# Shorter tail schedule for node-block finishing: closing times, per-block stage lags, emission order and row-split stores

A Trainium2 kernel in Tile, reviewed for correctness before it was run.

## The reference

~~~python
import numpy as np
import jax
import jax.numpy as jnp
def _softmax(x, axis=-1):
    return jax.nn.softmax(x, axis=axis)
def _gelu(x):
    return jax.nn.gelu(x, approximate=True)
def _silu(x):
    return jax.nn.silu(x)
def _sigmoid(x):
    return jax.nn.sigmoid(x)
def _layernorm(x, axis=-1, eps=1e-05):
    m = jnp.mean(x, axis=axis, keepdims=True)
    v = jnp.var(x, axis=axis, keepdims=True)
    return (x - m) / jnp.sqrt(v + eps)
def _scatter_add(tgt, idx, src, axis=0):
    return tgt.at[idx].add(src)
def _segment_sum(src, seg, n):
    return jax.ops.segment_sum(src, seg, n)
kernel_name = 'mk_gnn_resnorm_d2_gnn_r8_920a73'
def setup_inputs(seed: int=0):
    np.random.seed(seed)
    _w = jnp.asarray
    def _rec_inputs():
        import jax
        import jax.numpy as jnp
        _gk = jax.random.key(seed)
        x = -1.686e-05 + 1 * jax.random.normal(jax.random.fold_in(_gk, 1), (6250, 160), jnp.float32)
        src = jax.random.randint(jax.random.fold_in(_gk, 2), (200000,), 0, 6250, jnp.int32)
        dst = jnp.minimum((6250 * jax.random.uniform(jax.random.fold_in(_gk, 3), (200000,)) ** 2.0).astype(jnp.int32), 49999)
        _o = jnp.argsort(dst, stable=True)
        src = src[_o]
        dst = dst[_o]
        edge_attr_10 = jax.random.uniform(jax.random.fold_in(_gk, 12), (200000, 10), jnp.float32, 0.0, 1)
        edge_attr_4 = -0.000107899 + 1.00008 * jax.random.normal(jax.random.fold_in(_gk, 13), (200000, 4), jnp.float32)
        node_vec1 = jax.random.uniform(jax.random.fold_in(_gk, 15), (6250, 1), jnp.float32, 0.0, 1)
        return (x, src, dst, edge_attr_10, edge_attr_4, node_vec1)
    x, src, dst, edge_attr_10, edge_attr_4, node_vec1 = _rec_inputs()
    def _L0_gnn_setup():
        import jax, jax.numpy as jnp
        import numpy as np
        N, E = (6250, 100000)
        MUL0, MUL1 = (64, 32)
        D = MUL0 + 3 * MUL1
        INV3 = float(1.0 / np.sqrt(3.0))
        INV6 = float(1.0 / np.sqrt(6.0))
        C0 = float(1.0 / np.sqrt(MUL0 + MUL1))
        C1 = float(np.sqrt(3.0 / (MUL0 + 2 * MUL1)))
        LIN_S = float(1.0 / np.sqrt(MUL0))
        LIN_V = float(1.0 / np.sqrt(MUL1))
        key = jax.random.key(seed)
        ks = jax.random.split(key, 10)
        x = jax.random.normal(ks[0], (N, D), dtype=jnp.float32)
        sh = jax.random.normal(ks[1], (E, 4), dtype=jnp.float32)
        edge_index = jax.random.randint(ks[2], (2, E), 0, N, dtype=jnp.int64)
        W1 = jax.random.normal(ks[3], (MUL0, MUL0), dtype=jnp.float32)
        W2 = jax.random.normal(ks[4], (MUL1, MUL0), dtype=jnp.float32)
        W3 = jax.random.normal(ks[5], (MUL0, MUL1), dtype=jnp.float32)
        W4 = jax.random.normal(ks[6], (MUL1, MUL1), dtype=jnp.float32)
        W5 = jax.random.normal(ks[7], (MUL1, MUL1), dtype=jnp.float32)
        Ws = jax.random.normal(ks[8], (MUL0, MUL0), dtype=jnp.float32)
        Wv = jax.random.normal(ks[9], (MUL1, MUL1), dtype=jnp.float32)
        return {'x': x, 'sh': sh, 'W1': W1, 'W2': W2, 'W3': W3, 'W4': W4, 'W5': W5, 'Ws': Ws, 'Wv': Wv, 'edge_index': edge_index}
    _L0_gnn_all = _L0_gnn_setup()
    _L0_gnn_in = {k: v for k, v in _L0_gnn_all.items() if k in ('W1', 'W2', 'W3', 'W4', 'W5', 'Ws', 'Wv')}
    del _L0_gnn_all
    def _L1_gnn_setup():
        import jax, jax.numpy as jnp
        import numpy as np
        N_NODES = 6250
        N_EDGES = 100000
        MUL0, MUL1 = (64, 32)
        N_BASIS, N_RADIAL = (10, 100)
        W_NUMEL = 192
        NUM_NEIGHBORS = 16.0
        INV_SQRT3 = np.float32(1.0 / np.sqrt(3.0))
        RELU_GAIN = np.float32(np.sqrt(2.0))
        FAN_L2 = np.float32(np.sqrt(MUL0 + MUL1))
        def _fctp_scalar_attr(x0, x1, a, W0, W1):
            o0 = x0 @ W0 * a * (1.0 / np.sqrt(W0.shape[0]))
            o1 = jnp.einsum('nud,uw->nwd', x1, W1) * a[..., None] * (1.0 / np.sqrt(W1.shape[0]))
            return (o0, o1)
        key = jax.random.key(seed)
        ks = jax.random.split(key, 16)
        return {'node_input': jax.random.normal(ks[0], (N_NODES, MUL0 + 3 * MUL1), jnp.float32), 'node_attr': jnp.ones((N_NODES, 1), jnp.float32), 'edge_attr': jax.random.normal(ks[1], (N_EDGES, 4), jnp.float32), 'edge_length_embedded': jax.random.uniform(ks[2], (N_EDGES, N_BASIS), dtype=jnp.float32), 'W_si0': jax.random.normal(ks[3], (MUL0, MUL0), jnp.float32), 'W_si1': jax.random.normal(ks[4], (MUL1, MUL1), jnp.float32), 'W_l1_0': jax.random.normal(ks[5], (MUL0, MUL0), jnp.float32), 'W_l1_1': jax.random.normal(ks[6], (MUL1, MUL1), jnp.float32), 'W_l2_00': jax.random.normal(ks[7], (MUL0, MUL0), jnp.float32), 'W_l2_10': jax.random.normal(ks[8], (MUL1, MUL0), jnp.float32), 'W_l2_01': jax.random.normal(ks[9], (MUL0, MUL1), jnp.float32), 'W_l2_11': jax.random.normal(ks[10], (MUL1, MUL1), jnp.float32), 'W_fc1': jax.random.normal(ks[11], (N_BASIS, N_RADIAL), jnp.float32), 'W_fc2': jax.random.normal(ks[12], (N_RADIAL, W_NUMEL), jnp.float32), 'edge_src': jax.random.randint(ks[13], (N_EDGES,), 0, N_NODES), 'edge_dst': jax.random.randint(ks[14], (N_EDGES,), 0, N_NODES)}
    _L1_gnn_all = _L1_gnn_setup()
    _L1_gnn_in = {k: v for k, v in _L1_gnn_all.items() if k in ('W_si0', 'W_si1', 'W_l1_0', 'W_l1_1', 'W_l2_00', 'W_l2_10', 'W_l2_01', 'W_l2_11', 'W_fc1', 'W_fc2')}
    del _L1_gnn_all
    return {'x': x, 'src': src, 'dst': dst, 'edge_attr_10': edge_attr_10, 'edge_attr_4': edge_attr_4, 'node_vec1': node_vec1, 'L0_gnn_W1': _L0_gnn_in['W1'], 'L0_gnn_W2': _L0_gnn_in['W2'], 'L0_gnn_W3': _L0_gnn_in['W3'], 'L0_gnn_W4': _L0_gnn_in['W4'], 'L0_gnn_W5': _L0_gnn_in['W5'], 'L0_gnn_Ws': _L0_gnn_in['Ws'], 'L0_gnn_Wv': _L0_gnn_in['Wv'], 'L1_gnn_W_si0': _L1_gnn_in['W_si0'], 'L1_gnn_W_si1': _L1_gnn_in['W_si1'], 'L1_gnn_W_l1_0': _L1_gnn_in['W_l1_0'], 'L1_gnn_W_l1_1': _L1_gnn_in['W_l1_1'], 'L1_gnn_W_l2_00': _L1_gnn_in['W_l2_00'], 'L1_gnn_W_l2_10': _L1_gnn_in['W_l2_10'], 'L1_gnn_W_l2_01': _L1_gnn_in['W_l2_01'], 'L1_gnn_W_l2_11': _L1_gnn_in['W_l2_11'], 'L1_gnn_W_fc1': _L1_gnn_in['W_fc1'], 'L1_gnn_W_fc2': _L1_gnn_in['W_fc2']}
def reference(x, src, dst, edge_attr_10, edge_attr_4, node_vec1, L0_gnn_W1, L0_gnn_W2, L0_gnn_W3, L0_gnn_W4, L0_gnn_W5, L0_gnn_Ws, L0_gnn_Wv, L1_gnn_W_si0, L1_gnn_W_si1, L1_gnn_W_l1_0, L1_gnn_W_l1_1, L1_gnn_W_l2_00, L1_gnn_W_l2_10, L1_gnn_W_l2_01, L1_gnn_W_l2_11, L1_gnn_W_fc1, L1_gnn_W_fc2):
    import jax
    import jax.numpy as jnp
    def _L0_gnn_ref(x, sh, W1, W2, W3, W4, W5, Ws, Wv, edge_index):
        import jax, jax.numpy as jnp
        import numpy as np
        N, E = (6250, 100000)
        MUL0, MUL1 = (64, 32)
        D = MUL0 + 3 * MUL1
        INV3 = float(1.0 / np.sqrt(3.0))
        INV6 = float(1.0 / np.sqrt(6.0))
        C0 = float(1.0 / np.sqrt(MUL0 + MUL1))
        C1 = float(np.sqrt(3.0 / (MUL0 + 2 * MUL1)))
        LIN_S = float(1.0 / np.sqrt(MUL0))
        LIN_V = float(1.0 / np.sqrt(MUL1))
        n = x.shape[0]
        src, dst = (edge_index[0], edge_index[1])
        s = x[:, :MUL0]
        v = x[:, MUL0:].reshape(n, MUL1, 3)
        ss, vv = (s[src], v[src])
        e0 = sh[:, 0:1]
        e1 = sh[:, 1:4]
        dot = jnp.einsum('eui,ei->eu', vv, e1)
        out0 = C0 * (ss * e0 @ W1 + dot * INV3 @ W2)
        p3 = (ss @ W3)[:, :, None] * e1[:, None, :] * INV3
        p4 = jnp.einsum('eui,uw->ewi', vv * e0[:, :, None], W4) * INV3
        p5 = jnp.einsum('eui,uw->ewi', jnp.cross(vv, e1[:, None, :]), W5) * INV6
        out1 = C1 * (p3 + p4 + p5)
        m = jnp.concatenate([out0, out1.reshape(-1, 3 * MUL1)], axis=1)
        m_agg = jax.ops.segment_sum(m, dst, num_segments=n)
        hs = m_agg[:, :MUL0] @ Ws * LIN_S
        hv = jnp.einsum('nui,uw->nwi', m_agg[:, MUL0:].reshape(n, MUL1, 3), Wv) * LIN_V
        h = jnp.concatenate([hs, hv.reshape(n, 3 * MUL1)], axis=1)
        return x + jax.nn.relu(h)
    def _L1_gnn_ref(node_input, node_attr, edge_src, edge_dst, edge_attr, edge_length_embedded, W_si0, W_si1, W_l1_0, W_l1_1, W_l2_00, W_l2_10, W_l2_01, W_l2_11, W_fc1, W_fc2):
        import jax, jax.numpy as jnp
        import numpy as np
        N_NODES = 6250
        N_EDGES = 100000
        MUL0, MUL1 = (64, 32)
        N_BASIS, N_RADIAL = (10, 100)
        W_NUMEL = 192
        NUM_NEIGHBORS = 16.0
        INV_SQRT3 = np.float32(1.0 / np.sqrt(3.0))
        RELU_GAIN = np.float32(np.sqrt(2.0))
        FAN_L2 = np.float32(np.sqrt(MUL0 + MUL1))
        def _fctp_scalar_attr(x0, x1, a, W0, W1):
            o0 = x0 @ W0 * a * (1.0 / np.sqrt(W0.shape[0]))
            o1 = jnp.einsum('nud,uw->nwd', x1, W1) * a[..., None] * (1.0 / np.sqrt(W1.shape[0]))
            return (o0, o1)
        N = node_input.shape[0]
        x0 = node_input[:, :MUL0]
        x1 = node_input[:, MUL0:].reshape(N, MUL1, 3)
        a = node_attr
        h = jax.nn.relu(edge_length_embedded @ W_fc1 * (1.0 / np.sqrt(N_BASIS))) * RELU_GAIN
        w = h @ W_fc2 * (1.0 / np.sqrt(N_RADIAL))
        w0, w1, w2, w3 = (w[:, :64], w[:, 64:128], w[:, 128:160], w[:, 160:192])
        si0, si1 = _fctp_scalar_attr(x0, x1, a, W_si0, W_si1)
        l0, l1 = _fctp_scalar_attr(x0, x1, a, W_l1_0, W_l1_1)
        y0 = l0[edge_src]
        y1 = l1[edge_src]
        e0 = edge_attr[:, :1]
        e1 = edge_attr[:, 1:4]
        m0 = w0 * y0 * e0
        m1 = (w1 * y0)[:, :, None] * e1[:, None, :]
        m2 = (w2 * e0)[:, :, None] * y1
        m3 = w3 * jnp.einsum('eud,ed->eu', y1, e1) * INV_SQRT3
        inv = np.float32(1.0 / np.sqrt(NUM_NEIGHBORS))
        s0 = jax.ops.segment_sum(m0, edge_dst, num_segments=N) * inv
        s1 = jax.ops.segment_sum(m1, edge_dst, num_segments=N) * inv
        s2 = jax.ops.segment_sum(m2, edge_dst, num_segments=N) * inv
        s3 = jax.ops.segment_sum(m3, edge_dst, num_segments=N) * inv
        o0 = (s0 @ W_l2_00 + s3 @ W_l2_10) * a / FAN_L2
        o1 = (jnp.einsum('nud,uw->nwd', s1, W_l2_01) + jnp.einsum('nud,uw->nwd', s2, W_l2_11)) * a[..., None] / FAN_L2
        out0 = si0 + 0.5 * o0
        out1 = si1 + 0.5 * o1
        return jnp.concatenate([out0, out1.reshape(N, 3 * MUL1)], axis=1)
    edge_index = jnp.stack([src, dst])
    x = _layernorm(x + _L0_gnn_ref(x, edge_attr_4, L0_gnn_W1, L0_gnn_W2, L0_gnn_W3, L0_gnn_W4, L0_gnn_W5, L0_gnn_Ws, L0_gnn_Wv, edge_index), axis=-1)
    x = _layernorm(x + _L1_gnn_ref(x, node_vec1, src, dst, edge_attr_4, edge_attr_10, L1_gnn_W_si0, L1_gnn_W_si1, L1_gnn_W_l1_0, L1_gnn_W_l1_1, L1_gnn_W_l2_00, L1_gnn_W_l2_10, L1_gnn_W_l2_01, L1_gnn_W_l2_11, L1_gnn_W_fc1, L1_gnn_W_fc2), axis=-1)
    return x
_drawn_inputs = setup_inputs
def setup_inputs(seed=0):
    import zlib
    import numpy as np
    out = dict(_drawn_inputs(seed))
    spreads = {}
    factors = {}
    for name, (base, spread) in spreads.items():
        noise = np.random.default_rng([zlib.crc32(name.encode()), seed]).standard_normal(out[name].shape)
        drawn = base * np.exp(spread * noise) if base else spread * noise
        out[name] = jnp.asarray(drawn.astype(out[name].dtype))
    for name, factor in factors.items():
        out[name] = (out[name] * factor).astype(out[name].dtype)
    return out
~~~

## The kernel before

This version passed the check below.

Parts that the change does not touch are left out, as marked.

~~~python
import math
from contextlib import ExitStack
import concourse.bass as bass
import concourse.tile as tile
from concourse import bass_isa, mybir
from concourse.bass import ds
from concourse.masks import make_identity
from concourse._compat import with_exitstack
F32 = mybir.dt.float32
BF16 = mybir.dt.bfloat16
I32 = mybir.dt.int32
AF = mybir.ActivationFunctionType
ALU = mybir.AluOpType
AX = mybir.AxisListType
PSUM = bass.MemoryType.PSUM
P = 128
N = 6250
E = 200000
D = 160
M0, M1 = 64, 32
J = 4
CH = P * J
NCH = -(-E // CH)
NB = -(-N // P)
EPS = 1e-5
UNROLL = 4
C0 = 1.0 / math.sqrt(M0 + M1)
C1 = math.sqrt(3.0 / (M0 + 2 * M1))
INV3 = 1.0 / math.sqrt(3.0)
INV6 = 1.0 / math.sqrt(6.0)
LIN_S = 1.0 / math.sqrt(M0)
LIN_V = 1.0 / math.sqrt(M1)
FC_SCALE = math.sqrt(2.0) / math.sqrt(10.0) / math.sqrt(100.0)
L2_SCALE = 0.5 / math.sqrt(M0 + M1) / math.sqrt(16.0)
W = 32
NW = N + W + 2
HALF = 312
NWIN = HALF + 2 * (NCH - HALF)
WIDTHS = ((3, 32), (128, 16), (208, 24), (HALF, 32), (NCH, 24))
GRING = 8
PREPARE = 8
def expected(node, sign):
    f = math.sqrt(min(1.0, node / N))
    return (E * f + sign * 5.0 * math.sqrt(E * f * (1.0 - f))) / CH
def opening(b):
    return max(0, math.floor(expected(P * b, -1.0)))
def closing(b):
    return min(NCH - 1, math.ceil(expected(P * (b + 1), 1.0)) - 1)
def interleaved():
    units, groups = HALF // 8, list(range(HALF, NCH, 4))
    order = []
    for u in range(units):
        order += range(8 * u, 8 * u + 8)
        while len(groups) > 3 and (17 - (len(groups) - 3) + 1) * units <= (u + 1) * 18:
            order += range(groups[0], min(groups.pop(0) + 4, NCH))
    for g in groups:
        order += range(g, min(g + 4, NCH))
    return order
ORDER = interleaved()
POS = {c: i for i, c in enumerate(ORDER)}
LATE = next(b for b in range(NB) if opening(b) >= HALF)
def closings():
    last = -3
    at = {}
    for i, b in sorted((max(POS[c] for c in range(opening(b), closing(b) + 1)), b) for b in range(NB)):
        last = at[b] = max(i, last + 3)
    return at
CLOSE = closings()
def floor_of(c):
    done = [b for b in range(NB) if CLOSE[b] < POS[c]]
    near = [b for b in done if (b >= LATE) == (c >= HALF)] or [b for b in done if b < LATE]
    return P * (max(near) + 1) if near else 0
def windows(c):
    return (c,) if c < HALF else (HALF + 2 * (c - HALF), HALF + 2 * (c - HALF) + 1)
def width(c):
    return next(w for end, w in WIDTHS if c < end)
@with_exitstack
def gnn_kernel(ctx: ExitStack, tc: tile.TileContext, x, src, dst, ea, sh, avec,
               w1t, w2t, w3t, w4t, w5t, ws, wv, wsi0, wsi1, wl10, wl11,
               w00, w10, w01, w11, wfc1, wfc2, out):
    nc = tc.nc
    weights = (w1t, w2t, w3t, w4t, w5t, ws, wv, wsi0, wsi1, wl10, wl11, w00, w10, w01, w11, wfc1, wfc2)
    keep = ctx.enter_context(tc.tile_pool(name="keep", bufs=1))
    rel = keep.tile([P, NCH, J], F32, name="rel")
    srcs = keep.tile([P, NCH, J], I32, name="srcs")
    low = keep.tile([1, NWIN + 1], I32, name="low")
    fits = keep.tile([1, 1], I32, name="fits")
    ident = keep.tile([P, P], F32, name="ident")
    iota = keep.tile([P, W], F32, name="iota")
    early = keep.tile([P, 2, J, D], F32, name="early")
    ahead = {}
    with tc.manual_schedule(), tc.tile_pool(name="ends", bufs=1) as ep:
        dsts = ep.tile([P, NCH, J], I32, name="dsts")
        closed = ep.tile([1, NWIN], F32, name="closed")
        wide = ep.tile([1, NWIN], F32, name="wide")
# ... lines 96 to 112 left out
        mm = ep.tile([P, 2, NWIN], F32, name="mm")
        halves = [(slice(64 * h, 64 * h + 64), slice(HALF + h, NWIN, 2), slice(HALF, NCH)) for h in range(2)]
        parts = [(slice(0, P), slice(0, HALF), slice(0, HALF))] + halves
        nc.vector.memset(mm[:, :, HALF:NWIN], -2.0 * N)
        for rows, wins, chunks in parts:
            nc.vector.tensor_reduce(mm[rows, 0, wins], rel[rows, chunks, :], AX.X, ALU.max)
            nc.vector.tensor_reduce(mm[rows, 1, wins], rel[rows, chunks, :], AX.X, ALU.min)
            nc.vector.tensor_scalar(mm[rows, 1, wins], mm[rows, 1, wins], -1.0, None, op0=ALU.mult)
        mx = ep.tile([P, 2, NWIN], F32, name="mx")
        nc.gpsimd.partition_all_reduce(mx.rearrange("p a c -> p (a c)"), mm.rearrange("p a c -> p (a c)"),
                                       P, bass_isa.ReduceOp.max)
        ahead[1] = gathered(nc, early[:, 1], srcs, x, 1)
        nc.vector.memset(low, 0)
        lowf = ep.tile([1, NWIN], F32, name="lowf")
        nc.vector.tensor_scalar(lowf, mx[0:1, 1, :], -1.0, 0.0, op0=ALU.mult, op1=ALU.max)
        nc.vector.tensor_scalar(low[:, 0:NWIN], lowf, float(N), None, op0=ALU.min)
        far = ep.tile([1, 5], F32, name="far")
        span = ep.tile([1, NWIN], F32, name="span")
        nc.vector.tensor_add(span, mx[0:1, 0, :], mx[0:1, 1, :])
        nc.vector.tensor_sub(span, span, wide)
        nc.vector.tensor_reduce(far[:, 0:1], span, AX.X, ALU.max)
        for i, row in enumerate((mx[0:1, 0, 0:HALF], mx[0:1, 0, HALF:NWIN], mx[0:1, 1, :])):
            nc.vector.tensor_reduce(far[:, i + 1:i + 2], row, AX.X, ALU.max)
        nc.vector.tensor_add(closed, closed, mx[0:1, 1, :])
        nc.vector.tensor_reduce(far[:, 4:5], closed, AX.X, ALU.max)
        lim = ep.tile([1, 5], F32, name="lim")
        for i, v in enumerate((0, P * LATE, N + 1, 1, 1)):
            nc.vector.memset(lim[:, i:i + 1], float(v))
        nc.vector.tensor_tensor(far, far, lim, op=ALU.is_lt)
        nc.vector.tensor_reduce(fits, far, AX.X, ALU.min)
        for rows, wins, chunks in parts:
            n = chunks.stop - chunks.start
            nc.vector.tensor_tensor(rel[rows, chunks, :], rel[rows, chunks, :],
# ... lines 146 to 159 left out
def windowed(ctx: ExitStack, tc: tile.TileContext, x, srcs, rel, low, ident, iota, early, ahead, ea, sh, avec,
# ... lines 161 to 163 left out
    const = ctx.enter_context(tc.tile_pool(name="const", bufs=1))
    dram = ctx.enter_context(tc.tile_pool(name="dram", bufs=1, space=bass.MemoryType.DRAM))
    ytab = dram.tile([N, D], F32, name="ytab")
    btab = dram.tile([N, D], F32, name="btab")
    acc = const.tile([P, 5, NW], F32, name="acc")
    bank = ctx.enter_context(tc.tile_pool(name="bank", bufs=1, space=PSUM)).tile([P, 512], F32, name="bank")
    ring = const.tile([P, 3, J, 4, W], F32, name="S")
    eps = const.tile([P, 1], F32, name="eps")
    nc.vector.memset(eps, EPS)
    zero = const.tile([P, 5], F32, name="zero")
    nc.vector.memset(zero, 0.0)
    a_sb = const.tile([P, NB], F32, name="a_sb")
    wb = const.tile([P, 5, D], F32, name="wb")
    wn = const.tile([P, 2 * D], F32, name="wn")
    wn2 = const.tile([M1, 2 * D], F32, name="wn2")
    wc = const.tile([P, 5, D], F32, name="wc")
    fc1 = const.tile([P, 100], F32, name="fc1")
    fc2 = const.tile([100, 192], F32, name="fc2")
    def clear(k):
        nc.scalar.activation(acc[:, k, :], zero[:, 0:1].to_broadcast([P, NW]), AF.Copy)
    def prepare(wp, wpp):
# ... lines 185 to 190 left out
        wss = wp.tile([M0, M0], F32, name="wss")
        nc.sync.dma_start(wss, ws)
        wvs = wp.tile([M1, M1], F32, name="wvs")
        nc.sync.dma_start(wvs, wv)
        def product(name, wt, right, scale):
            k, m = wt.shape
            n = right.shape[1]
            ts = wp.tile([k, m], F32, name=name + "_t")
            nc.sync.dma_start(ts, wt)
            pp = wpp.tile([P, D], F32, name="ph")[:m, :n]
            nc.tensor.matmul(pp, ts, right, start=True, stop=True)
            r = wp.tile([m, n], F32, name=name + "_s")
# ... lines 203 to 209 left out
        def put(k, block, half, w, vec, sign=1.0):
            g, r = block, k
            cols = slice(0, M0) if vec is None else slice(M0 + M1 * vec, M0 + M1 * (vec + 1))
            nc.vector.tensor_scalar(wb[32 * r:32 * r + 32, g, cols], w[32 * half:32 * half + 32, :],
                                    sign, None, op0=ALU.mult)
# ... lines 215 to 232 left out
        for i in range(3):
            v = slice(M0 + M1 * i, M0 + M1 * (i + 1))
            nc.sync.dma_start(wc[0:32, 2 + i, v], w11)
            for f in range(2):
# ... lines 237 to 244 left out
    def sums(layer, table, gp, hp):
        with ExitStack() as s:
            wp = s.enter_context(tc.tile_pool(name=f"w{layer}", bufs=2))
            np_ = s.enter_context(tc.tile_pool(name=f"n{layer}", bufs=2))
            if not layer:
                pn = s.enter_context(tc.tile_pool(name="pn", bufs=1, space=PSUM))
                up = s.enter_context(tc.tile_pool(name="up", bufs=1))
            pa = s.enter_context(tc.tile_pool(name=f"pa{layer}", bufs=3 if layer else 4, space=PSUM))
            if layer:
                xp = s.enter_context(tc.tile_pool(name="xp", bufs=1))
                ph_ = s.enter_context(tc.tile_pool(name="ph", bufs=1, space=PSUM))
                pp = s.enter_context(tc.tile_pool(name="pp", bufs=2, space=PSUM))
            s.enter_context(tc.manual_schedule())
            G, S, SH, ET, H, M, PA, AT, RAW = {}, {}, {}, {}, {}, {}, {}, {}, {}
            def load(c):
                if layer or c not in ahead:
                    G[c] = gathered(nc, gp.tile([P, J, D], F32, name="g"), srcs, table, c)
                else:
                    G[c] = ahead.pop(c)
                if c % 4 == 0 and layer:
                    if POS[c] % 8 >= 4:
                        et = xp.tile([P, 2, CH], F32, name="et")
                    else:
                        et = early.rearrange("p a j d -> p (a j d)")
                        et = et[:, :2 * CH].rearrange("p (s e) -> p s e", s=2)
                    ET[c // 4] = et
                    for i in range(2):
                        if c + 4 <= NCH:
                            nc.sync.dma_start(et[64 * i:64 * i + 10, :, :],
                                              ea[:, c * CH:(c + 4) * CH].rearrange("f (s i e) -> f s i e", s=2, i=2)[:, :, i, :])
                        else:
                            for k in range(c + i, NCH, 2):
                                nc.sync.dma_start(et[64 * i:64 * i + 10, (k - c) // 2, :], ea[:, k * CH:(k + 1) * CH])
# ... lines 278 to 280 left out
            GROUPS = sorted(((a, min(32, end - a)) for begin, end in ((0, HALF), (HALF, NCH))
                             for a in range(begin, end, 32)), key=lambda g: POS[g[0]])
            fetched, last = {}, -2
            for first, n in GROUPS:
                fetched[first] = max(0, POS[first] - 8, last + 2)
                last = POS[first]
            def group(c):
                return c - (c - (c >= HALF) * HALF) % 32
            def attributes(first, n):
                raw = RAW[first] = hp.tile([P, 512], F32, name="raw")
# ... lines 291 to 295 left out
            def turn(first):
                sht = SH[first] = hp.tile([P, 16, 32], F32, name="sh1" if first >= HALF else "sh0")
                nc.vector.transpose(sht, RAW.pop(first).rearrange("r (p f) -> r f p", f=16))
            def onehot(c):
                if group(c) == c:
# ... lines 301 to 309 left out
            def hidden(c):
                if c % 2 == 0:
                    ph = H["p"] = ph_.tile([100, 2, CH], F32, name="ph")
# ... lines 313 to 316 left out
                H[c] = wp.tile([100, J, P], F32, name="h")
                nc.scalar.activation(H[c], H["p"][:, c % 2, :].rearrange("f (p j) -> f j p", j=J),
                                     AF.Relu, scale=FC_SCALE)
            def message(c):
                m = M[c] = wp.tile([P, J, 320], F32, name="m")
                h = H.pop(c)
                for q in range(0, J, 2):
                    pw = pp.tile([P, 2, 192], F32, name="pw")
# ... lines 325 to 336 left out
            def matmuls(c):
                one = S.pop(c)
                t = M.pop(c) if layer else G[c]
                n = t.shape[2]
                h = P // len(windows(c))
                PA[c] = [pa.tile([P, n + D], F32, name="ab") for w in windows(c)]
                for j in range(J):
                    for i, ab in enumerate(PA[c]):
                        nc.tensor.matmul(ab[:, :n], one[h * i:h * i + h, j, :, :], t[h * i:h * i + h, j, :],
                                         start=(j == 0), stop=(j == J - 1), skip_group_check=True)
                del G[c]
            def add(c):
                for w, ab in zip(windows(c), PA.pop(c)):
                    if w % 8 == 0:
                        n = min(8, NWIN - w)
                        _, AT[w // 8] = nc.values_load_multi_w_load_instructions(
                            low[0:1, w:w + n], engines=[mybir.EngineType.DVE], min_val=0, max_val=N,
                            skip_runtime_bounds_check_because="clamped on chip")
                    n = D * (layer + 1)
                    tr = ab[:, n:].rearrange("p (b f) -> p b f", f=W)
                    blocks = ab[:, :n].rearrange("p (l b f) -> p l b f", b=5, f=32)
                    if layer:
                        nc.vector.transpose(tr, blocks[:, 1])
                        nc.vector.transpose(tr[0:32], blocks[0:32, 0])
                    else:
                        nc.vector.transpose(tr, blocks[:, 0])
                    v = acc[:, :, ds(AT[w // 8][w % 8], width(c))]
                    nc.vector.tensor_tensor(v, v, tr[:, :, :width(c)], op=ALU.add)
            T = {}
            def rows(b):
                return min(P, N - b * P)
            def projected(name, pool, weights, b):
                r = rows(b)
                po = T[name, b] = pool.tile([P, D], F32, name=name)
                for g in range(5):
                    lhs = acc[:, g, b * P:b * P + r]
                    nc.tensor.matmul(po[:r], lhs, weights[:, g, :], start=(g == 0), stop=(g == 4))
            def deviation(b):
                r = rows(b)
                sd = T["sd", b] = np_.tile([P, 1], F32, name="sd")
                nc.scalar.activation(sd[:r], T["mv", b][:r, 1:2], AF.Sqrt, bias=eps[:r])
            def moments(b, z):
                r = rows(b)
                stats = np_.tile([P, 6], F32, name="stats")
                nc.vector.bn_stats(stats[:r], z[:r])
                mv = T["mv", b] = np_.tile([P, 2], F32, name="mv")
                nc.vector.bn_aggr(mv[:r], stats[:r])
            def normed(name, b):
                r = rows(b)
                rs = np_.tile([P, 1], F32, name="rs")
                nc.vector.reciprocal(rs[:r], T.pop(("sd", b))[:r])
                o = T[name, b] = T.pop(("z", b))
                nc.vector.tensor_scalar(o[:r], o[:r], T.pop(("mv", b))[:r, 0:1], rs[:r],
                                        op0=ALU.subtract, op1=ALU.mult)
            def rows_of(name, table, b):
                t = T[name, b] = np_.tile([P, D], F32, name=name)
                nc.sync.dma_start(t[:rows(b)], table[b * P:b * P + rows(b), :])
            def fetch(b):
                rows_of("xt", x, b)
            def project(b):
                projected("ph", pn, wb, b)
            def rectify(b):
                r = rows(b)
                rl = T["rl", b] = np_.tile([P, D], F32, name="rl")
                nc.scalar.activation(rl[:r], T.pop(("ph", b))[:r], AF.Relu)
                nc.scalar.activation(acc[:, :, b * P:b * P + r], zero[:, :, None].to_broadcast([P, 5, r]), AF.Copy)
            def residual(b):
                r = rows(b)
                z = T["z", b] = np_.tile([P, D], F32, name="z")
                nc.vector.scalar_tensor_tensor(z[:r], T.pop(("xt", b))[:r], 2.0, T.pop(("rl", b))[:r],
                                               op0=ALU.mult, op1=ALU.add)
                moments(b, z)
            def turned(b):
                r = rows(b)
                x1 = T["x1", b]
                xp = T["xp", b] = pn.tile([P, 2, P], F32, name="xp")
                nc.tensor.transpose(xp[:, 0, :r], x1[:r, 0:P], ident[:r, :r])
                nc.tensor.transpose(xp[:M1, 1, :r], x1[:r, P:D], ident[:r, :r])
            def kept(b):
                r = rows(b)
                xp = T.pop(("xp", b))
                xT = T["xT", b] = np_.tile([P, 2, P], F32, name="xT")
                nc.scalar.activation(xT[:, 0, :r], xp[:, 0, :r], AF.Copy)
                nc.scalar.activation(xT[:M1, 1, :r], xp[:M1, 1, :r], AF.Copy)
            def linear(b):
                r = rows(b)
                xT = T.pop(("xT", b))
                pl = T["pl", b] = pn.tile([P, 2 * D], F32, name="pl")
                nc.tensor.matmul(pl[:r], xT[:, 0, :r], wn, start=True, stop=False)
                nc.tensor.matmul(pl[:r], xT[:M1, 1, :r], wn2, start=False, stop=True)
            def written(b):
                r = rows(b)
                pl = T.pop(("pl", b))
                y = np_.tile([P, D], F32, name="y")
                nc.scalar.activation(y[:r], pl[:r, 0:D], AF.Copy, scale=a_sb[:r, b:b + 1])
                nc.scalar.dma_start(ytab[b * P:b * P + r, :], y[:r])
                base = np_.tile([P, D], F32, name="base")
                nc.vector.scalar_tensor_tensor(base[:r], pl[:r, D:2 * D], a_sb[:r, b:b + 1], T.pop(("x1", b))[:r],
                                               op0=ALU.mult, op1=ALU.add)
                nc.sync.dma_start(btab[b * P:b * P + r, :], base[:r])
            def fetch_base(b):
                rows_of("base", btab, b)
            def project_last(b):
                r = rows(b)
                po = T["po", b] = bank[:, J * W:J * W + D]
                for g in range(5):
                    lhs = acc[:, g, b * P:b * P + r]
                    nc.tensor.matmul(po[:r], lhs, wc[:, g, :], start=(g == 0), stop=(g == 4))
            def residual_last(b):
                r = rows(b)
                z = T["z", b] = np_.tile([P, D], F32, name="z")
                nc.vector.scalar_tensor_tensor(z[:r], T.pop(("po", b))[:r], a_sb[:r, b:b + 1],
                                               T.pop(("base", b))[:r], op0=ALU.mult, op1=ALU.add)
                moments(b, z)
            def sent(b):
                normed("o", b)
                nc.sync.dma_start(out[b * P:b * P + rows(b), :], T.pop(("o", b))[:rows(b)])
            if layer:
                stages = [(load, 0), (onehot, 1), (hidden, 1), (add, 4), (message, 2), (matmuls, 3)]
                parts = [(fetch_base, 3), (project_last, 5), (residual_last, 6), (deviation, 7), (sent, 8)]
            else:
                stages = [(load, 0), (onehot, 1), (add, 3), (matmuls, 2)]
                parts = [(fetch, 4), (project, 6), (rectify, 7), (residual, 8), (deviation, 9),
                         (lambda b: normed("x1", b), 10), (turned, 11), (kept, 12), (linear, 13), (written, 14)]
            for t in range(max(CLOSE.values()) + 16):
                for f, lag in stages:
                    if 0 <= t - lag < NCH:
                        f(ORDER[t - lag])
                for f, lag in reversed(parts):
                    for b in range(NB):
                        if CLOSE[b] == t - lag:
                            f(b)
                if not layer:
                    for k in range(2 * t, min(2 * t + 2, 5)):
                        clear(k)
                if not layer and t == PREPARE:
                    prepare(up, pn)
    with tc.tile_pool(name="g", bufs=GRING) as gp, tc.tile_pool(name="sh", bufs=1) as hp:
        sums(0, x, gp, hp)
        sums(1, ytab, gp, hp)
@with_exitstack
def general(ctx: ExitStack, tc: tile.TileContext, x, srcs, rel, dst, ea, sh, avec,
            w1t, w2t, w3t, w4t, w5t, ws, wv, wsi0, wsi1, wl10, wl11,
            w00, w10, w01, w11, wfc1, wfc2, out):
    nc = tc.nc
    const = ctx.enter_context(tc.tile_pool(name="any_const", bufs=1))
    dram = ctx.enter_context(tc.tile_pool(name="any_dram", bufs=1, space=bass.MemoryType.DRAM))
    ytab = dram.tile([N, D], F32, name="ytab")
    dsts = rel.bitcast(I32)
    nc.sync.dma_start(dsts, dst)
    a_sb = const.tile([P, NB], F32, name="a_sb")
    nc.sync.dma_start(a_sb, avec)
    ident = const.tile([P, P], F32, name="ident")
    make_identity(nc, ident)
    iota = const.tile([P, P], F32, name="iota")
    nc.gpsimd.iota(iota, pattern=[[1, P]], base=0, channel_multiplier=0,
                   allow_small_or_imprecise_dtypes=True)
    blk = const.tile([P, NB], F32, name="blk")
    nc.gpsimd.iota(blk, pattern=[[P, NB]], base=0, channel_multiplier=0,
                   allow_small_or_imprecise_dtypes=True)
    zl = const.tile([P, P], BF16, name="zl")
    nc.vector.memset(zl, 0.0)
    zr = const.tile([P, 512], BF16, name="zr")
    nc.vector.memset(zr, 0.0)
    eps = const.tile([P, 1], F32, name="eps")
    nc.vector.memset(eps, EPS)
    bnd = const.tile([1, 2, NB], I32, name="bnd")
    with tc.tile_pool(name="any_rng", bufs=1) as rp, tc.tile_pool(name="any_rngp", bufs=1, space=PSUM) as rpp:
        dstf = rp.tile([P, NCH, J], F32, name="dstf")
        nc.vector.tensor_copy(dstf, dsts)
        mm = rp.tile([P, 2, NCH], F32, name="mm")
        nc.vector.tensor_reduce(mm[:, 0, :], dstf, AX.X, ALU.max)
        nc.vector.tensor_reduce(mm[:, 1, :], dstf, AX.X, ALU.min)
        nc.vector.tensor_scalar(mm[:, 1, :], mm[:, 1, :], -1.0, None, op0=ALU.mult)
        mx = rp.tile([P, 2, NCH], F32, name="mx")
        nc.gpsimd.partition_all_reduce(mx.rearrange("p a c -> p (a c)"), mm.rearrange("p a c -> p (a c)"),
                                       P, bass_isa.ReduceOp.max)
        ends = rp.tile([P, 2], F32, name="ends")
        nc.gpsimd.iota(ends[:, 0:1], pattern=[[0, 1]], base=0, channel_multiplier=P,
                       allow_small_or_imprecise_dtypes=True)
        nc.vector.tensor_scalar(ends[:, 1:2], ends[:, 0:1], -1.0, float(-P), op0=ALU.mult, op1=ALU.add)
        cs = rp.tile([P, 2, NCH], F32, name="cs")
# ... lines 519 to 521 left out
        t = rp.tile([P, NCH], F32, name="t")
        nc.vector.tensor_scalar(t, mx[:, 1, :], ends[:, 1:2], None, op0=ALU.is_gt)
        touch = rp.tile([P, NCH], F32, name="touch")
        nc.vector.scalar_tensor_tensor(touch, mx[:, 0, :], ends[:, 0:1], t, op0=ALU.is_ge, op1=ALU.mult)
        nc.vector.tensor_mul(cs, cs, touch[:, None, :].to_broadcast([P, 2, NCH]))
        far = rp.tile([P, 2], F32, name="far")
        nc.vector.tensor_reduce(far, cs, AX.X, ALU.max)
        st = rp.tile([P, 2], F32, name="st")
        nc.vector.tensor_scalar(st[:, 0:1], far[:, 1:2], -1.0, float(NCH), op0=ALU.mult, op1=ALU.add)
        nc.vector.tensor_sub(st[:, 1:2], far[:, 0:1], st[:, 0:1])
        nc.vector.tensor_scalar(st[:, 1:2], st[:, 1:2], 0.0, None, op0=ALU.max)
        nc.vector.tensor_scalar(st[:, 0:1], st[:, 0:1], float(NCH - 1), None, op0=ALU.min)
        for i in range(2):
            pt = rpp.tile([1, P], F32, name="pt")
            nc.tensor.transpose(pt, st[:, i:i + 1], ident)
            nc.vector.tensor_copy(bnd[:, i, :], pt[:, :NB])
    wb = const.tile([P, 5, D], F32, name="wb")
    nc.vector.memset(wb, 0.0)
    wn = const.tile([P, 2 * D], F32, name="wn")
    nc.vector.memset(wn, 0.0)
    wn2 = const.tile([M1, 2 * D], F32, name="wn2")
    nc.vector.memset(wn2, 0.0)
    wc = const.tile([P, 4, D], F32, name="wc")
    nc.vector.memset(wc, 0.0)
    fc1 = const.tile([10, 100], F32, name="fc1")
    nc.scalar.dma_start(fc1, wfc1)
    fc2 = const.tile([100, 192], F32, name="fc2")
    nc.scalar.dma_start(fc2, wfc2)
    with tc.tile_pool(name="any_wp", bufs=1) as wp, tc.tile_pool(name="any_wpp", bufs=2, space=PSUM) as wpp:
        wss = wp.tile([M0, M0], F32, name="wss")
        nc.sync.dma_start(wss, ws)
        wvs = wp.tile([M1, M1], F32, name="wvs")
        nc.sync.dma_start(wvs, wv)
        def product(name, wt, right, scale):
            k, m = wt.shape
            n = right.shape[1]
            ts = wp.tile([k, m], F32, name=name + "_t")
            nc.sync.dma_start(ts, wt)
            pp = wpp.tile([m, n], F32, name="pp")
            nc.tensor.matmul(pp, ts, right, start=True, stop=True)
            r = wp.tile([m, n], F32, name=name + "_s")
# ... lines 563 to 569 left out
        def put(k, block, half, w, vec, sign=1.0):
            g, r = divmod(5 * k + block, 4)
            cols = slice(0, M0) if vec is None else slice(M0 + M1 * vec, M0 + M1 * (vec + 1))
            nc.vector.tensor_scalar(wb[32 * r:32 * r + 32, g, cols], w[32 * half:32 * half + 32, :],
                                    sign, None, op0=ALU.mult)
# ... lines 575 to 592 left out
        def place(block, half, w, vec):
            g, r = divmod(block, 4)
            cols = slice(0, M0) if vec is None else slice(M0 + M1 * vec, M0 + M1 * (vec + 1))
            nc.scalar.dma_start(wc[32 * r:32 * r + 32, g, cols], w[32 * half:32 * half + 32, :])
        for half in range(2):
# ... lines 598 to 603 left out
        for g in range(4):
            rows = P if g < 3 else M0
            nc.vector.tensor_scalar(wc[:rows, g, :], wc[:rows, g, :], L2_SCALE, None, op0=ALU.mult)
        for block in (5, 9, 13):
# ... lines 608 to 610 left out
    base = const.tile([P, NB, D], F32, name="base")
    def sums(layer, table, acc):
        width = acc.shape[2]
        banks = -(-width // 512)
        with ExitStack() as s:
            pipe_pool = s.enter_context(tc.tile_pool(name=f"any_pipe{layer}", bufs=1))
            work = s.enter_context(tc.tile_pool(name=f"any_work{layer}", bufs=3))
            ps_acc = s.enter_context(tc.tile_pool(name=f"any_psa{layer}", bufs=1, space=PSUM))
            ps_w = s.enter_context(tc.tile_pool(name=f"any_psw{layer}", bufs=2, space=PSUM)) if layer else None
            with tc.For_i(0, NB, 1) as b:
# ... lines 621 to 624 left out
                ids = work.tile([P, P], F32, name="ids", bufs=1)
                first = work.tile([P, 1], F32, name="first", bufs=1)
                nc.vector.tensor_copy(first, blk[:, ds(b, 1)])
                nc.vector.tensor_scalar(ids, iota, first, None, op0=ALU.add)
                ps = ps_acc.tile([P, banks, 512], F32, name="ps")
                for k in range(banks):
                    nc.tensor.matmul(ps[:, k, :], zl, zr, start=True, stop=False, skip_group_check=True)
                def chunk(i):
                    return nc.s_assert_within(lo + i, 0, NCH - 1,
                                              skip_runtime_bounds_check_because="lo + n is at most NCH")
                def load(pipe, i):
                    c = chunk(i)
# ... lines 637 to 652 left out
                def compute(pipe, i, r):
# ... lines 654 to 657 left out
                    df = work.tile([P, J], F32, name="df")
                    nc.vector.tensor_copy(df, dsts[:, ds(c, 1), :].rearrange("p a j -> p (a j)"))
                    if layer:
                        ph = ps_w.tile([100, CH], F32, name="ph")
                        nc.tensor.matmul(ph, fc1, et, start=True, stop=True)
                        h = work.tile([100, CH], F32, name="h", bufs=2)
                        nc.scalar.activation(h, ph, AF.Relu, scale=FC_SCALE)
                        hv = h.rearrange("f (p j) -> f j p", j=J)
                    for j in range(J):
                        oh = work.tile([P, P], F32, name="oh")
                        nc.vector.tensor_scalar(oh, ids, df[:, j:j + 1], None, op0=ALU.is_equal)
                        os = work.tile([P, 4, P], F32, name="os")
# ... lines 670 to 673 left out
                        if layer:
                            pw = ps_w.tile([P, 192], F32, name="pw")
                            nc.tensor.matmul(pw, hv[:, j, :], fc2, start=True, stop=True)
                            m = messages(pw, g[j], work)
                            parts = [m[:, 0:160],
                                     m[:, 160:384].rearrange("p (a f) -> p a f", f=32)[:, 0:5:2, :],
                                     m[:, 224:320],
                                     m[:, 160:384].rearrange("p (a f) -> p a f", f=32)[:, 2:7:2, :]]
                            outs = [ps[:, 0, 0:160]] + [ps[:, 0, 160 + 96 * k:256 + 96 * k] for k in range(3)]
                        else:
                            parts = [g[j]] * 4
                            outs = [ps[:, k // 2, (k % 2) * D:(k % 2) * D + D] for k in range(4)]
                        for k in range(4):
                            nc.tensor.matmul(outs[k], os[:, k, :], parts[k], start=False, stop=False,
                                             skip_group_check=True)
                tc.For_i_pipelined([load, compute], 0, n, pool=pipe_pool, unroll=UNROLL)
                if layer:
                    half = width // 2
                    nc.vector.tensor_copy(acc[:, ds(b, 1), :half], ps[:, :, :half])
                    nc.scalar.activation(acc[:, ds(b, 1), half:], ps[:, :, half:width], AF.Copy)
                else:
                    nc.vector.tensor_copy(acc[:, ds(b, 1), 0:320], ps[:, 0:1, 0:320])
                    nc.scalar.activation(acc[:, ds(b, 1), 320:640], ps[:, 1:2, 0:320], AF.Copy)
    def messages(pw, y, work):
        m = work.tile([P, 384], F32, name="m")
# ... lines 699 to 707 left out
    def norm(o, z, rows, pool):
        stats = pool.tile([P, 6], F32, name="stats")
        nc.vector.bn_stats(stats[:rows], z)
        mv = pool.tile([P, 2], F32, name="mv")
        nc.vector.bn_aggr(mv[:rows], stats[:rows])
        sd = pool.tile([P, 1], F32, name="sd")
        nc.scalar.activation(sd[:rows], mv[:rows, 1:2], AF.Sqrt, bias=eps[:rows])
        rs = pool.tile([P, 1], F32, name="rs")
        nc.vector.reciprocal(rs[:rows], sd[:rows])
        nc.vector.tensor_scalar(o, z, mv[:rows, 0:1], rs[:rows], op0=ALU.subtract, op1=ALU.mult)
    with tc.tile_pool(name="any_acc0p", bufs=1) as ap0:
        acc = ap0.tile([P, NB, 4 * D], F32, name="acc0")
        sums(0, x, acc)
        with tc.tile_pool(name="any_n0", bufs=3) as np_, tc.tile_pool(name="any_n0t", bufs=1, space=PSUM) as pt, \
                tc.tile_pool(name="any_n0m", bufs=2, space=PSUM) as pm:
            for b in range(NB):
                r = min(P, N - b * P)
                xt = np_.tile([P, D], F32, name="xt")
                nc.sync.dma_start(xt[:r], x[b * P:b * P + r, :])
                tp = pt.tile([P, 5, P], F32, name="tp")
                for g in range(5):
                    nc.tensor.transpose(tp[:, g, :], acc[:, b, g * P:(g + 1) * P], ident)
                at = np_.tile([P, 5, P], F32, name="at")
                nc.vector.tensor_copy(at[:, 0:2, :], tp[:, 0:2, :])
                nc.scalar.activation(at[:, 2:5, :], tp[:, 2:5, :], AF.Copy)
                ph = pm.tile([P, D], F32, name="ph")
                for g in range(5):
                    nc.tensor.matmul(ph, at[:, g, :], wb[:, g, :], start=(g == 0), stop=(g == 4))
                rl = np_.tile([P, D], F32, name="rl")
                nc.scalar.activation(rl, ph, AF.Relu)
                z = np_.tile([P, D], F32, name="z")
                nc.vector.scalar_tensor_tensor(z[:r], xt[:r], 2.0, rl[:r], op0=ALU.mult, op1=ALU.add)
                x1 = np_.tile([P, D], F32, name="x1")
                norm(x1[:r], z[:r], r, np_)
                xp = pt.tile([P, 2, P], F32, name="xp")
                nc.tensor.transpose(xp[:, 0, :r], x1[:r, 0:P], ident[:r, :r])
                nc.tensor.transpose(xp[:M1, 1, :r], x1[:r, P:D], ident[:r, :r])
                xT = np_.tile([P, 2, P], F32, name="xT")
                nc.scalar.activation(xT[:, 0, :r], xp[:, 0, :r], AF.Copy)
                nc.vector.tensor_copy(xT[:M1, 1, :r], xp[:M1, 1, :r])
                pl = pm.tile([P, 2 * D], F32, name="pl")
                nc.tensor.matmul(pl[:r], xT[:, 0, :r], wn, start=True, stop=False)
                nc.tensor.matmul(pl[:r], xT[:M1, 1, :r], wn2, start=False, stop=True)
                y = np_.tile([P, D], F32, name="y")
                nc.scalar.activation(y[:r], pl[:r, 0:D], AF.Copy, scale=a_sb[:r, b:b + 1])
                nc.scalar.dma_start(ytab[b * P:b * P + r, :], y[:r])
                nc.vector.scalar_tensor_tensor(base[:r, b, :], pl[:r, D:2 * D], a_sb[:r, b:b + 1], x1[:r],
                                               op0=ALU.mult, op1=ALU.add)
    with tc.tile_pool(name="any_acc1p", bufs=1) as ap1:
        acc = ap1.tile([P, NB, 448], F32, name="acc1")
        sums(1, ytab, acc)
        with tc.tile_pool(name="any_n1", bufs=3) as np_, tc.tile_pool(name="any_n1t", bufs=2, space=PSUM) as pt, \
                tc.tile_pool(name="any_n1m", bufs=2, space=PSUM) as pm:
            for b in range(NB):
                r = min(P, N - b * P)
                tp = pt.tile([P, 4, P], F32, name="tp")
                at = np_.tile([P, 4, P], F32, name="at")
                for g in range(4):
                    w = min(P, 448 - g * P)
                    nc.tensor.transpose(tp[:w, g, :], acc[:, b, g * P:g * P + w], ident)
                nc.vector.tensor_copy(at[:, 0:2, :], tp[:, 0:2, :])
                nc.scalar.activation(at[:, 2, :], tp[:, 2, :], AF.Copy)
                nc.scalar.activation(at[:M0, 3, :], tp[:M0, 3, :], AF.Copy)
                po = pm.tile([P, D], F32, name="po")
                for g in range(4):
                    w = min(P, 448 - g * P)
                    nc.tensor.matmul(po, at[:w, g, :], wc[:w, g, :], start=(g == 0), stop=(g == 3))
                z = np_.tile([P, D], F32, name="z")
                nc.vector.scalar_tensor_tensor(z[:r], po[:r], a_sb[:r, b:b + 1], base[:r, b, :],
                                               op0=ALU.mult, op1=ALU.add)
                o = np_.tile([P, D], F32, name="o")
                norm(o[:r], z[:r], r, np_)
                nc.sync.dma_start(out[b * P:b * P + r, :], o[:r])
def kernel(**inputs):
# ... lines 782 to 792 left out
    arrays = {
# ... lines 794 to 797 left out
        "sh": padded(inp["edge_attr_4"], ep).reshape(NCH, P, J * 4),
        "avec": padded(inp["node_vec1"], NB * P).reshape(NB, P).T,
    }
    for i in range(1, 6):
        arrays[f"w{i}t"] = inp[f"L0_gnn_W{i}"].T
    for name, key in (("ws", "L0_gnn_Ws"), ("wv", "L0_gnn_Wv"), ("wsi0", "L1_gnn_W_si0"), ("wsi1", "L1_gnn_W_si1"),
                      ("wl10", "L1_gnn_W_l1_0"), ("wl11", "L1_gnn_W_l1_1"), ("w00", "L1_gnn_W_l2_00"),
                      ("w10", "L1_gnn_W_l2_10"), ("w01", "L1_gnn_W_l2_01"), ("w11", "L1_gnn_W_l2_11"),
                      ("wfc1", "L1_gnn_W_fc1"), ("wfc2", "L1_gnn_W_fc2")):
        arrays[name] = inp[key]
    arrays = {k: np.ascontiguousarray(v) for k, v in arrays.items()}
    nc = bacc.Bacc("TRN2", target_bir_lowering=False, num_devices=1)
    args = [nc.dram_tensor(f"in_{k}", v.shape, mybir.dt.from_np(v.dtype), kind="ExternalInput").ap()
            for k, v in arrays.items()]
    args.append(nc.dram_tensor("out_0", (N, D), F32, kind="ExternalOutput").ap())
# ... lines 813 to 818 left out
~~~

## The change

The change shortens the tail of both layers, where the last node blocks wait through a long software pipeline after the final edge chunks. Blocks that close at or after position `FINAL` use shorter lags, and the last closings may be two trips apart instead of three. Work within a trip is now emitted block by block, oldest closing first, so a block may run several of its stages in one trip. The `ytab` and `out` stores of the partial last block are split into a part whose row count is a multiple of 16 and a remainder, so that the large part spreads over more DMA engines.

~~~diff
--- before.py
+++ after.py
@@ -38,8 +38,9 @@
 NWIN = HALF + 2 * (NCH - HALF)
 WIDTHS = ((3, 32), (128, 16), (208, 24), (HALF, 32), (NCH, 24))
 GRING = 8
 PREPARE = 8
+FINAL = NCH - 25
 def expected(node, sign):
     f = math.sqrt(min(1.0, node / N))
     return (E * f + sign * 5.0 * math.sqrt(E * f * (1.0 - f))) / CH
 def opening(b):
@@ -62,9 +63,9 @@
 def closings():
     last = -3
     at = {}
     for i, b in sorted((max(POS[c] for c in range(opening(b), closing(b) + 1)), b) for b in range(NB)):
-        last = at[b] = max(i, last + 3)
+        last = at[b] = max(i, last + (2 if i >= NCH - 12 else 3))
     return at
 CLOSE = closings()
 def floor_of(c):
     done = [b for b in range(NB) if CLOSE[b] < POS[c]]
@@ -364,8 +365,13 @@
                     nc.vector.tensor_tensor(v, v, tr[:, :, :width(c)], op=ALU.add)
             T = {}
             def rows(b):
                 return min(P, N - b * P)
+            def sent_rows(engine, b, to, from_):
+                cut = rows(b) // 16 * 16
+                for part in (slice(0, cut), slice(cut, rows(b))):
+                    if part.start < part.stop:
+                        engine.dma_start(to[part], from_[part])
             def projected(name, pool, weights, b):
                 r = rows(b)
                 po = T[name, b] = pool.tile([P, D], F32, name=name)
                 for g in range(5):
@@ -428,9 +434,9 @@
                 r = rows(b)
                 pl = T.pop(("pl", b))
                 y = np_.tile([P, D], F32, name="y")
                 nc.scalar.activation(y[:r], pl[:r, 0:D], AF.Copy, scale=a_sb[:r, b:b + 1])
-                nc.scalar.dma_start(ytab[b * P:b * P + r, :], y[:r])
+                sent_rows(nc.scalar, b, ytab[b * P:b * P + r, :], y)
                 base = np_.tile([P, D], F32, name="base")
                 nc.vector.scalar_tensor_tensor(base[:r], pl[:r, D:2 * D], a_sb[:r, b:b + 1], T.pop(("x1", b))[:r],
                                                op0=ALU.mult, op1=ALU.add)
                 nc.sync.dma_start(btab[b * P:b * P + r, :], base[:r])
@@ -449,23 +455,25 @@
                                                T.pop(("base", b))[:r], op0=ALU.mult, op1=ALU.add)
                 moments(b, z)
             def sent(b):
                 normed("o", b)
-                nc.sync.dma_start(out[b * P:b * P + rows(b), :], T.pop(("o", b))[:rows(b)])
+                sent_rows(nc.sync, b, out[b * P:b * P + rows(b), :], T.pop(("o", b)))
             if layer:
                 stages = [(load, 0), (onehot, 1), (hidden, 1), (add, 4), (message, 2), (matmuls, 3)]
-                parts = [(fetch_base, 3), (project_last, 5), (residual_last, 6), (deviation, 7), (sent, 8)]
+                parts = [(fetch_base, 3, 2), (project_last, 5, 4), (residual_last, 6, 5), (deviation, 7, 5),
+                         (sent, 8, 6)]
             else:
                 stages = [(load, 0), (onehot, 1), (add, 3), (matmuls, 2)]
-                parts = [(fetch, 4), (project, 6), (rectify, 7), (residual, 8), (deviation, 9),
-                         (lambda b: normed("x1", b), 10), (turned, 11), (kept, 12), (linear, 13), (written, 14)]
+                parts = [(fetch, 4, 1), (project, 6, 3), (rectify, 6, 4), (residual, 8, 4), (deviation, 9, 4),
+                         (lambda b: normed("x1", b), 10, 5), (turned, 11, 5), (kept, 12, 5), (linear, 13, 7),
+                         (written, 14, 7)]
             for t in range(max(CLOSE.values()) + 16):
                 for f, lag in stages:
                     if 0 <= t - lag < NCH:
                         f(ORDER[t - lag])
-                for f, lag in reversed(parts):
-                    for b in range(NB):
-                        if CLOSE[b] == t - lag:
+                for b in sorted(CLOSE, key=CLOSE.get):
+                    for f, lag, short in parts:
+                        if CLOSE[b] == t - (short if CLOSE[b] >= FINAL else lag):
                             f(b)
                 if not layer:
                     for k in range(2 * t, min(2 * t + 2, 5)):
                         clear(k)
~~~

## The check

The check is the build for the chip, then a run in the instruction-level simulator with its race detector on. The run must end, and the outputs must be finite and agree with the reference within bounds. The ways it can end:

A. it passes
B. a data race: two accesses to the same memory (SBUF, PSUM or DRAM) that nothing orders, a PSUM bank conflict among them
C. a semaphore race: a wait that different increments can meet, or an increment or clear that is not ordered with a wait and can change what the wait sees
D. deadlock or hang: instructions wait on each other for ever, whether the build finds the cycle, the simulator stops, or the run times out
E. NaN or inf turns up in an output or on the way
F. wrong values: finite, but they differ from the reference by more than the check allows
G. a read of memory that was never written or still holds another tile's data, or an access out of bounds
H. the build refuses the kernel: no space, an operand or instruction that the hardware rules do not allow, or a check of the builder such as low-precision accumulation
I. the chip stops the program with an error

## The review, before the run

The largest risk is slot reuse under `manual_schedule`. A short-lag block can overtake a long-lag one in pools with `bufs=1` or `bufs=2`, so the closings are needed as numbers.

**Closings.** `NCH` is 391, `NB` is 49 and `LATE` is 32. The last 11 positions hold chunks 380–390, and unit 38 sits at 372–379. The late closings come out as:
- b26 at 356, b45 at 363, b27 at max(365, 363+3) = 366, b28 at 370 and b29 at 375;
- b30 at 379, b31 at 381, b46 at 383, b47 at 387 and b48 at 390.

`FINAL` is 366, so b27 is the first short block. The only real overtaking is b27 against b45.

**Layer 0, PSUM pool `pn`, one slot per tag.**
- `ph`: at t=369 the order is project(45), rectify(45), project(27). Moving the long rectify lag to 6 puts the reader of b45 ahead of the next writer. b27 rectifies at 370, and b28 projects at 373.
- `xp`: b27 uses it wholly at 371. b45 turns at 374 and is kept at 375, and b28 turns at 375 after that, because `sorted(CLOSE, key=CLOSE.get)` visits b45 first.
- `pl`: b27 is linear and written at 373. b45 is linear at 376 and written at 377, then b28 is linear at 377.

No writer precedes the previous tile's last reader in program order, so no wait points forward.

**Layer 0, `np_`, two slots per tag.**
- `xt`: b45 and b27 are both live from 367. b28 fetches at 371, after residual(45) in the same trip.
- `z`, live to `written`: b26 ends at 370 before b27 begins. b27 and b45 overlap to 373, then b28 starts at 374 beside b45. Later, b30 and b31 overlap, and b46 starts at 387 after b30 ended at 386.
- `mv`: b27 and b45 overlap at 371, which makes two.
- `xT`: b45 and b28 overlap at 375, which makes two.
- `rl` and `sd` never exceed two.

For long blocks three trips apart, `z` is freed at +14 before the block six later needs it, since older blocks are emitted first.

**Layer 1.** `po` is a fixed slice of `bank`. Project and residual run at 368/369 for b45, 370/371 for b27, 383/384 for b30, 385/386 for b31 and 387/388 for b46, so they never interleave. Each group of five matmuls is issued together and starts with `start=(g == 0)`, so its bits are cleared before it accumulates. `base` peaks at two.

**Accumulator order.** Layer 0 adds at lag 3 and projects at short lag 3. Layer 1 adds at 4 and projects at 4. Stages are emitted before block parts, so the last add precedes the projection. This spot deserves the least trust: DVE writes `acc` through `ds(AT[...])`, and PE now reads it in the same trip, with no distance to hide a missed dependency. The dynamic slice must be tracked conservatively. The existing ACT clears and DVE adds on `acc` already rely on that.

**Clearing.** `rectify` follows `project` in the list even when both fall in one trip. Later windows start at or above `floor_of(c)`, which the on-chip test of `closed` enforces. Earlier closings tighten a floor only for chunks such as 384, which must start at node 6016. The expected boundary is chunk 383.24 with a sigma near 0.12, so this holds easily, and a failure would select `general`.

**Stores.** The last block has 106 rows, so `sent_rows` gives 0:96 and 96:106. The two parts are disjoint, complete and inside the written rows. Other blocks give 0:128 and skip the empty part. By the Trainium skill page "DMA: Bandwidth & Descriptors", 96 rows use 16 engines where 106 would use two. Layer 1 gathers still follow every `ytab` write as a tracked dependency.

**Found safe.**
- The dictionary keys for each block are produced before they are popped under both lag sets.
- The loop reaches `max(CLOSE)+16` = 406 trips, and the last part is at 397.
- Tuple arity matches in `parts`, and `stages` is unchanged.
- `prepare` at t=8 still precedes every projection.
- Arithmetic and dtypes are untouched, and no tile was added.

Chances: A 89%, B 3%, C 1%, D 3%, E 0.5%, F 1.5%, G 1%, H 0.8%, I 0.2%.

Forecast: A.

## The result

The version passed the check. It also gave the right result on a Trainium2 chip.

## An earlier try

An earlier version of this change deadlocked:

~~~text
DeadlockException: Deadlock detected!
Tile z_11918 (needed by I-11919, InstTensorScalarPtr from kernel.py::412) is waiting for a slot of tag 'z' (without tag= or offset=, a tile's tag is its name) of pool 'n0' (bufs=2); all of that tag's slots are held by z_11720, z_11909.
If the tiles on a line above must be live at the same time, raise bufs= for their tag or give some of them another tag.
  line 821, in kernel: with tile.TileContext(nc) as tc:
~~~

From that version to this one:

~~~diff
--- before.py
+++ after.py
@@ -33,19 +33,19 @@
 FC_SCALE = math.sqrt(2.0) / math.sqrt(10.0) / math.sqrt(100.0)
 L2_SCALE = 0.5 / math.sqrt(M0 + M1) / math.sqrt(16.0)
 W = 32
 NW = N + W + 2
 HALF = 312
 NWIN = HALF + 2 * (NCH - HALF)
 WIDTHS = ((3, 32), (128, 16), (208, 24), (HALF, 32), (NCH, 24))
 GRING = 8
 PREPARE = 8
-FINAL = NCH - 14
+FINAL = NCH - 25
 def expected(node, sign):
     f = math.sqrt(min(1.0, node / N))
     return (E * f + sign * 5.0 * math.sqrt(E * f * (1.0 - f))) / CH
 def opening(b):
     return max(0, math.floor(expected(P * b, -1.0)))
 def closing(b):
     return min(NCH - 1, math.ceil(expected(P * (b + 1), 1.0)) - 1)
 def interleaved():
     units, groups = HALF // 8, list(range(HALF, NCH, 4))
@@ -58,19 +58,19 @@
         order += range(g, min(g + 4, NCH))
     return order
 ORDER = interleaved()
 POS = {c: i for i, c in enumerate(ORDER)}
 LATE = next(b for b in range(NB) if opening(b) >= HALF)
 def closings():
     last = -3
     at = {}
     for i, b in sorted((max(POS[c] for c in range(opening(b), closing(b) + 1)), b) for b in range(NB)):
-        last = at[b] = max(i, last + (2 if i >= FINAL else 3))
+        last = at[b] = max(i, last + (2 if i >= NCH - 12 else 3))
     return at
 CLOSE = closings()
 def floor_of(c):
     done = [b for b in range(NB) if CLOSE[b] < POS[c]]
     near = [b for b in done if (b >= LATE) == (c >= HALF)] or [b for b in done if b < LATE]
     return P * (max(near) + 1) if near else 0
 def windows(c):
     return (c,) if c < HALF else (HALF + 2 * (c - HALF), HALF + 2 * (c - HALF) + 1)
 def width(c):
@@ -457,21 +457,21 @@
             def sent(b):
                 normed("o", b)
                 sent_rows(nc.sync, b, out[b * P:b * P + rows(b), :], T.pop(("o", b)))
             if layer:
                 stages = [(load, 0), (onehot, 1), (hidden, 1), (add, 4), (message, 2), (matmuls, 3)]
                 parts = [(fetch_base, 3, 2), (project_last, 5, 4), (residual_last, 6, 5), (deviation, 7, 5),
                          (sent, 8, 6)]
             else:
                 stages = [(load, 0), (onehot, 1), (add, 3), (matmuls, 2)]
-                parts = [(fetch, 4, 1), (project, 6, 3), (rectify, 7, 4), (residual, 8, 4), (deviation, 9, 4),
-                         (lambda b: normed("x1", b), 10, 5), (turned, 11, 5), (kept, 12, 5), (linear, 13, 6),
-                         (written, 14, 6)]
+                parts = [(fetch, 4, 1), (project, 6, 3), (rectify, 6, 4), (residual, 8, 4), (deviation, 9, 4),
+                         (lambda b: normed("x1", b), 10, 5), (turned, 11, 5), (kept, 12, 5), (linear, 13, 7),
+                         (written, 14, 7)]
             for t in range(max(CLOSE.values()) + 16):
                 for f, lag in stages:
                     if 0 <= t - lag < NCH:
                         f(ORDER[t - lag])
                 for b in sorted(CLOSE, key=CLOSE.get):
                     for f, lag, short in parts:
                         if CLOSE[b] == t - (short if CLOSE[b] >= FINAL else lag):
                             f(b)
                 if not layer:
~~~

## Which parts matter

Each of these was run through the same check:

- the change without its part at lines 432 to 432 (from `nc.scalar.dma_start(ytab[b * P:b * P + r, :], y[:r])`) of the kernel before: passed the check
- the change without its part at lines 453 to 460 (from `nc.sync.dma_start(out[b * P:b * P + rows(b), :], T.pop(("o", b))[:rows`) of the kernel before: was refused by the build ("ValueError: not enough values to unpack (expected 3, got 2) /   line 820, in kernel: gnn_kernel(tc, *args) /   line 152, in gnn_kernel: windowed(tc, x, srcs, rel, low, ident, iota, early, ahead, ea, sh, avec, *weights, out)")

## Why

The tag that the earlier try overfilled is `z` of pool `n0`, which has two slots (`bufs=2`). `normed` renames the tile: `o = T[name, b] = T.pop(("z", b))`. In layer 0 a `z` therefore lives from `residual` to the last read in `written`, `T.pop(("x1", b))[:r]`.

The late closings are b26 356, b45 363, b27 366, b28 370, b29 375, b30 379, b31 381, b46 383, b47 387 and b48 390.

**The earlier try.** With `FINAL = NCH - 14` = 377, blocks 27 to 29 kept the long lags.
- Block 28's `z` lived over trips 378–384 and block 29's over 383–389.
- Block 30, now short, wrote its `z` at 379+4 = 383. This is the first trip at which three are live.

In code order, block 28's and block 29's `z` come first, then block 30's write, then `written(28)` in trip 384 and `written(29)` in trip 389. Block 30's write on VectorE waits for a slot. The reads that would free one stand behind it on the same engine, so nothing moves.

The numbers in the message agree. One number per tile or instruction, from block 29's `residual` through block 30's `rectify`, runs from `z_11909` to `z_11918`. That makes `z_11720` block 28's.

**Why this version fits.** `FINAL = NCH - 25` = 366 makes b27, b28 and b29 short, with `residual` at +4 and `written` at +7.
- The `z` spans are b26 364–370, b27 370–373, b45 371–377, b28 374–377 and b29 379–382.
- After them come b30 383–386, b31 385–388, b46 387–390, b47 391–394 and b48 394–397. There are never more than two.
- The test is `CLOSE[b] >= FINAL`, and b27 sits exactly on 366. With 367, b27 would live 374–380, and trip 374 would hold b45, b27 and b28. By count that is the same deadlock (not run).

**The one-slot PSUM pool `pn`.** Making b27 and b28 short brings them against the long b45, and three lags changed with it: long `rectify`, short `linear` and short `written`.
- `ph`: b45 and b27 both project at 369. Long `rectify` at 6 frees the tile in that trip, before b27 is visited. At the old 7 the release would come at 370, behind the next write.
- `pl`: `linear(45)` is at 376 and `written(45)` at 377. Short `linear` at 7 puts b28 at 377, after it. At the old 6, b28 would ask at 376.
- `xp`: `kept(45)` and `turned(28)` both fall in 375.

In these shared trips `for b in sorted(CLOSE, key=CLOSE.get):` emits b45 first. With either old lag the next write would stand before the release in code order. The write is on TensorE and the release on other engines, so whether that alone deadlocks is not shown (not run separately).

**Sums.** The last add of a block has lag 3 in layer 0 and 4 in layer 1, and the short projections have the same lags. The `stages` loop comes first in the trip, so program order puts the add before the matmul that reads `acc`. Where a block closes at its last chunk's own position, as b28 does, a lag one smaller would project without that chunk (not run).

**Layer 1.** The shared slice `bank[:, J * W:J * W + D]` is projected and read at 368/369, 370/371, 374/375, 379/380, 383/384, 385/386, 387/388, 391/392 and 394/395. No two uses interleave.

**Left-out parts.** The run without the `ytab` store change passed, so that split is not needed for correctness. The run without the second part was refused because `parts` kept pairs while the loop unpacks three. It says nothing about the lags.

**Not settled.** The runs do not separate the single lag changes. They do not show whether the inputs took `windowed` or `general`. The meaning of `manual_schedule` as keeping code order is inferred from the name and the deadlock.

## On a chip

This version also gave the right result on a Trainium2 chip for these inputs. It does not show which of `windowed` and `general` ran. Left open is the time saved: that 96 rows use 16 DMA engines where 106 use two rests on the Trainium skill's page "DMA: Bandwidth & Descriptors", and no timing is shown.

## The review in hindsight

The forecast was right. The deciding step was to compute the late closings as numbers and lay the lifetimes of each tag beside its slot count. "`z`, live to `written`: b26 ends at 370 before b27 begins. b27 and b45 overlap to 373, then b28 starts at 374 beside b45" is the same kind of count that the earlier try fails, at trip 383 with b28, b29 and b30.

It also saw why a lag of a long block had moved: "Moving the long rectify lag to 6 puts the reader of b45 ahead of the next writer." The same reading holds for `pl`, where it placed `linear(28)` at 377 after `written(45)`.

It opened with slot reuse as the largest risk; at the place it named for least trust, the same-trip handover of `acc`, the check reported nothing. The earlier try broke on slots, and the slot margin is thin: `FINAL` equals b27's closing exactly, and the review noted that b27 is the first short block without saying what one trip later would do.

## What to carry to other kernels

When a change lets some items of a software pipeline run with shorter lags, compute the real start trips and list each tag's live tiles per trip against its `bufs`, above all where the last long item meets the first short ones. Follow a tile through renames to its last access, read or write, since that access frees the slot. Where two items share a trip, check that the emission order places the release before the next write. A cutoff that looks like a tuning constant can decide between a fitting schedule and a deadlock.
